# A change to a kernel

A Trainium2 kernel in Tile. Each change is traced through the code before it is run; then its result is given, and at the end why.

## The inputs

From the reference program:

~~~python
kernel_name = 'mk_adj_ffn_d2_adj_256_383f1e'
~~~

The reference program's inputs, by name, type and shape:

~~~text
x: float32 [3327, 256]
adj: int32 [3327, 3327]
L0_gnn_W: float32 [256, 256]
L0_gnn_b: float32 [256]
L0_ffn_gate_w: float32 [256, 16]
L0_ffn_gate_b: float32 [16]
L0_ffn_w1: float32 [16, 256, 512]
L0_ffn_w2: float32 [16, 256, 512]
L0_ffn_w3: float32 [16, 512, 256]
L1_gnn_W: float32 [256, 256]
L1_gnn_a: float32 [512]
L1_ffn_router_w1: float32 [256, 128]
L1_ffn_router_b1: float32 [128]
L1_ffn_router_w2: float32 [128, 6]
L1_ffn_router_b2: float32 [6]
L1_ffn_expert_w1: float32 [6, 256, 256]
L1_ffn_expert_b1: float32 [6, 256]
L1_ffn_expert_w2: float32 [6, 256, 256]
L1_ffn_expert_b2: float32 [6, 256]
L1_ffn_expert_w3: float32 [6, 256, 256]
L1_ffn_expert_b3: float32 [6, 256]
~~~

## The kernel

This version passes the check below. Parts that the changes do not touch are left out, as marked.

~~~python
from contextlib import ExitStack, contextmanager, nullcontext
import concourse.bass as bass
import concourse.tile as tile
from concourse import mybir
from concourse.ap import dram_disjoint_views
from concourse.masks import make_identity, make_upper_triangular
from concourse._compat import with_exitstack
F32 = mybir.dt.float32
I32 = mybir.dt.int32
BF16 = mybir.dt.bfloat16
F32R = mybir.dt.float32r
DRAM = bass.MemoryType.DRAM
AF = mybir.ActivationFunctionType
OP = mybir.AluOpType
AX = mybir.AxisListType
PSUM = bass.MemoryType.PSUM
P = 128
# ... lines 18 to 46 left out
):
    nc = tc.nc
    N, D = x.shape
    E0, _, H0 = ffn0_w1.shape
    E1, _, H1 = ffn1_w1.shape
    RH = router_w1.shape[1]
    KD = D // P
    NT = -(-N // P)
    NP = NT * P
    NF = N // P
    BT = 4
    CHUNKS = [list(range(t, min(t + BT, NT))) for t in range(0, NT, BT)]
    GRAPH = [CHUNKS[:3]]
    while sum(map(len, GRAPH)) < len(CHUNKS):
        c = sum(map(len, GRAPH))
        GRAPH.append(CHUNKS[c : c + (2 if len(CHUNKS) - c > 2 else 1)])
    DL = D - 1
    assert RH == P and D == KD * P
    def rows(t):
        return min(P, N - t * P)
# ... lines 67 to 73 stand in the diff
    MASK = len(GRAPH[0]) * BT * P
    NE = sum(map(len, GRAPH[0]))
# ... lines 76 to 82 stand in the diff
    assert EARLY1 < LATE1 and len(LOW) >= len(GRAPH[0])
    LATE0 = USUAL0 - 8
# ... lines 85 to 90 stand in the diff
    work = ctx.enter_context(tc.tile_pool(name="work", bufs=2))
    ps_mm = ctx.enter_context(tc.tile_pool(name="ps_mm", bufs=2, space=PSUM))
    ps_c = [ctx.enter_context(tc.tile_pool(name=f"ps_{c}", bufs=2, space=PSUM)) for c in range(3)]
    xs = keep.tile([P, NT, D], F32, name="xs")
    hd = dram.tile([NP, D], F32, name="hd")
    lists = [
        dram.tile([E * NP + 2 * P, 3], I32, name=f"list{i}") for i, E in enumerate((E0, E1))
    ]
    views = [dram_disjoint_views(li[:, :], 2 * NT) for li in lists]
    hd_of = dram_disjoint_views(hd[:, :], 2)
    xd = dram.tile([NP + P, D], F32, name="xd")
    xd_of = dram_disjoint_views(xd[:, :], 2)
    xe = dram.tile([NP + P, D], F32, name="xe")
    zd = dram.tile([2 * NP, D], F32, name="zd")
    *zviews, zd_low = dram_disjoint_views(zd[:, :], 2 * SLOTS1 + 1)
    def row_bc(v, name, t=None):
        n = v.shape[0]
        t = const.tile([P, n], F32, name=name) if t is None else t
        nc.scalar.dma_start(t, bass.AP(tensor=v.tensor, offset=v.offset, ap=[[0, P], [1, n]]))
# ... lines 110 to 118 left out
    ones = const.tile([P, P], F32, name="ones")
    nc.vector.memset(ones, 1.0)
    ones_h = const.tile([P, P], BF16, name="ones_h")
# ... lines 122 to 124 left out
    def iota(name, shape, pattern, base, mult, dtype=F32):
# ... lines 126 to 129 left out
    later = []
    rev = iota("rev", [P, BT, E0], [[0, BT], [-1, E0]], E0, 0)
    start_e = iota("start_e", [P, BT, E0], [[0, BT], [NP, E0]], 0, 0)
    def slot_numbers(name, size, back):
        t = const.tile([P, 4], F32, name=name)
        nc.gpsimd.iota(t[:, 0:2], pattern=[[-back, 2]], base=0, channel_multiplier=1, allow_small_or_imprecise_dtypes=True)
        nc.gpsimd.iota(t[:, 2:3], pattern=[[0, 1]], base=0, channel_multiplier=size, allow_small_or_imprecise_dtypes=True)
        later.append(lambda: nc.vector.tensor_scalar(t[:, 3:4], t[:, 0:1], float(back), None, op0=OP.is_lt))
        return t
    slot_p = slot_numbers("slot_p", P, 2)
    slot_p1 = slot_numbers("slot_p1", S1, 3)
    odd = const.tile([P, 1], F32, name="odd")
    nc.gpsimd.iota(odd.bitcast(I32), pattern=[[0, 1]], base=0, channel_multiplier=1)
    halves = const.tile([P, 2], F32, name="halves")
    def halves_later():
        nc.vector.tensor_scalar(odd.bitcast(I32), odd.bitcast(I32), 1, None, op0=OP.bitwise_and)
# ... lines 146 to 151 stand in the diff
        nc.gpsimd.iota(where, pattern=[[P, NT], [0, 2], [0, 3]], base=0, channel_multiplier=1)
        wheres.append(where)
    nc.gpsimd.iota(wheres[1][:, :, :, 0], pattern=[[2 * P, NT], [1, 2]], base=0, channel_multiplier=2)
    none = const.tile([P, 1], F32, name="none")
    some = const.tile([P, 1], F32, name="some")
    def none_later():
        nc.vector.tensor_scalar(none, slot_p[:, 0:1], float(N - NF * P), None, op0=OP.is_ge)
        nc.vector.tensor_scalar(some, none, -1.0, 1.0, op0=OP.mult, op1=OP.add)
        nc.vector.tensor_scalar(none, none, float(FAR), None, op0=OP.mult)
    later.append(none_later)
    small = {}
    def operands():
        for i, w in enumerate((gnn0_wt, gnn1_w)):
            small[f"w{i}"] = (by_chunk(w, f"w{i}t", w0[1][i][:, :, :D]), row_bc(w[DL, :], f"w{i}r", w0[1][i][:, 0, D : 2 * D]))
        small["gw"], small["gb"] = by_chunk(gate_w, "gw"), row_bc(gate_b, "gb")
        small["a"] = row_bc(gnn1_a[D:], "a_bc")
        small["rw1"] = by_chunk(router_w1, "rw1")
        small["rb1"] = const.tile([P, 1], F32, name="rb1")
        nc.scalar.dma_start(small["rb1"], router_b1.rearrange("(p o) -> p o", o=1))
        small["rw2"] = const.tile([P, E1], F32, name="rw2")
# ... lines 172 to 175 left out
    def free_places():
        spare = [w.rearrange("p a b -> p (a b)" if len(w.shape) == 3 else "p a b c -> p (a b c)") for w in w0[0]]
        for i, li in enumerate(lists):
# ... lines 179 to 187 left out
            for t, to, base, step in pieces:
                nc.gpsimd.memset(t, 0)
                at = t[:, :, 0]
# ... lines 191 to 202 left out
    last = {}
    under_way = {"list": [], "slot": []}
    def few_under_way(kind, ins):
        names = under_way[kind]
        if len(names) >= 4:
            tc.add_manual_dep(ins.ins, names[-4], mybir.DependencyInfo(mybir.DependencyClass.Sync, mybir.DependencyReason.DATA))
        names.append(ins.ins.name)
        return ins
    def rsqrt(v, n):
        r = work.tile([P, BT], F32, name="ln_rstd")[:, :n]
        nc.vector.tensor_scalar(r.bitcast(I32), v.bitcast(I32), 1, None, op0=OP.arith_shift_right)
# ... lines 214 to 221 left out
    def norm(ts, gpsimd=False):
        n = len(ts)
        st = work.tile([P, BT, 6], F32, name="ln_st")
# ... lines 225 to 242 left out
    def dispatch(blk, logits, E, rows_of, seen, second_softmax):
        n, t0 = len(blk), blk[0]
        def col(name):
            return work.tile([P, BT], F32, name=name)[:, :n]
        def full(name):
            return work.tile([P, BT, E0], F32, name=name)[:, :n, :E]
# ... lines 249 to 259 left out
        v, hot = [], []
# ... lines 261 to 280 left out
        nc.vector.tensor_tensor(took, hot[0], hot[1], op=OP.add)
# ... lines 282 to 284 left out
        ps = ps_mm.tile([P, 512], F32, name="mm")
# ... lines 286 to 291 left out
        at = full("t_at")
        nc.vector.tensor_tensor(at, pos, start_e[:, :n, :E], op=OP.add)
        sums = work.tile([P, E0], BF16, name="t_sums")[:, :E]
        with nc.allow_low_precision("counts up to the number of tiles"):
            nc.vector.tensor_reduce(sums, took.rearrange("p t e -> p e t"), AX.X, OP.add)
        if not second_softmax and t0 <= HEAD[-1][-1] < t0 + n:
            head = work.tile([P, E0], BF16, name="t_head", bufs=1)
            with nc.allow_low_precision("counts up to the number of tiles"):
                nc.vector.tensor_reduce(head, took[:, : HEAD[-1][-1] + 1 - t0, :].rearrange("p t e -> p e t"), AX.X, OP.add)
            nc.vector.tensor_tensor(seen_head, seen, head, op=OP.add)
        nc.vector.tensor_tensor(seen, seen, sums, op=OP.add)
        if second_softmax and blk is LOW[-1]:
            nc.vector.tensor_copy(seen_low, seen)
        idx = work.tile([P, 2, BT], I32, name="t_idx")
        for i in range(2):
            nc.vector.tensor_tensor(hot[i], hot[i], at, op=OP.mult)
            nc.vector.tensor_reduce(v[i], hot[i], AX.X, OP.add)
            if blk[-1] >= NF:
                nc.vector.tensor_scalar(v[i][:, n - 1 :], v[i][:, n - 1 :], none, None, op0=OP.max)
# ... lines 311 to 322 stand in the diff
        if low is not None:
            nc.tensor.matmul(ps[:, E : 2 * E], ones_h, low, start=True, stop=True)
        def small(name, w=E, dtype=F32):
# ... lines 326 to 332 stand in the diff
        if mixed:
            nc.vector.tensor_copy(d.rearrange(by_turn, h=2), nt.rearrange(by_half, h=2))
        else:
            nc.vector.tensor_copy(d[:, :E], nt)
        if taken is not None:
            nc.vector.tensor_tensor(d[:, :E], d[:, :E], taken, op=OP.subtract)
        if low is not None:
            lim = small("s_lim", G)
            for i in range(G // E):
                nc.vector.tensor_tensor(lim[:, i * E : (i + 1) * E], ps[:, E : 2 * E], start_e[:, 0, :E], op=OP.add)
        if finals:
            at0 = small("s_at0", G)
            nc.vector.scalar_tensor_tensor(at0[:, :E], taken, float(size), start_e[:, 0, :E], op0=OP.mult, op1=OP.add)
            nc.vector.tensor_scalar(d[:, E:], d[:, :E], 1.0, None, op0=OP.min)
            nc.vector.tensor_tensor(d[:, :E], d[:, :E], d[:, E:], op=OP.subtract)
            nc.vector.scalar_tensor_tensor(at0[:, E:], d[:, :E], float(size), at0[:, :E], op0=OP.mult, op1=OP.add)
        nc.vector.tensor_tensor_scan(end, ones[:, :G], d, 0.0, op0=OP.mult, op1=OP.add)
        le, hot, es = small("s_le", G + 1), small("s_hot", G), small("s_es", 2)
        number, place = slot_p[:, 0:2], slot_p[:, 2:3]
# ... lines 352 to 387 left out
        second = small("s_second", 2)
# ... lines 389 to 396 left out
        if first:
            own = small("s_own")
            nc.vector.tensor_copy(own, d)
        nc.vector.tensor_tensor(d, end, d, op=OP.subtract)
        if first:
            had = small("s_had")
            if mixed:
                nc.vector.tensor_scalar(had, end, end[:, E - 1 : E], float(first), op0=OP.subtract, op1=OP.add)
            else:
                nc.vector.tensor_scalar(had, d, -1.0, float(first), op0=OP.mult, op1=OP.add)
            nc.vector.tensor_scalar(had, had, 0.0, None, op0=OP.max)
            nc.vector.tensor_tensor(had, had, own, op=OP.min)
            if mixed:
                nc.vector.tensor_copy(own.rearrange(by_half, h=2), had.rearrange(by_turn, h=2))
                had = own
        if taken is not None and not finals:
            nc.vector.tensor_tensor(d, d, taken, op=OP.subtract)
        if mixed:
            nc.vector.scalar_tensor_tensor(d.rearrange(by_turn, h=2), end.rearrange(by_turn, h=2), float(size),
                                           start_e[:, 0, :E].rearrange(by_half, h=2), op0=OP.mult, op1=OP.add)
        else:
            nc.vector.scalar_tensor_tensor(d, d, -float(size), at0 if finals else start_e[:, 0, :E], op0=OP.mult, op1=OP.add)
        nc.vector.tensor_tensor(hot, hot, d, op=OP.mult)
# ... lines 420 to 426 stand in the diff
        if low is not None:
            bad = work.tile([P, 1], BF16, name="s_bad", bufs=1)
            nc.vector.tensor_scalar(at, at, place, second[:, 0:1], op0=OP.add, op1=OP.is_lt)
            nc.vector.tensor_scalar(bad, slot_p[:, 0:1], float(late), at, op0=OP.is_ge, op1=OP.mult)
            early["bad"] = bad
# ... lines 432 to 437 stand in the diff
        nc.vector.tensor_tensor(table[:, 3:4], table[:, 3:4], ps[:, 0:1], op=OP.add)
        nc.vector.tensor_scalar(table[:, 3:4], table[:, 3:4], 1.0, None, op0=OP.min)
        nc.vector.tensor_scalar(table[:, 4:5], table[:, 3:4], -1.0, 1.0, op0=OP.mult, op1=OP.add)
    def asked(table, s):
        with in_order(), ExitStack() as behind:
            for name in ("slot", "dve", "act", "pool"):
                behind.enter_context(tc.issue_after(last[name].ins))
            _, (is_one,) = nc.values_load_multi_w_load_instructions(table[s : s + 1, 3:4], min_val=0, max_val=1, bass_reorder=False)
            tc.mark_branch_hint_location(f"more{s}", "LikelyTaken", [e.engine for e in (nc.tensor, nc.vector, nc.scalar, nc.gpsimd, nc.sync)])
        return is_one, f"more{s}"
    @contextmanager
    def more(is_one, label):
        last.clear()
        under_way["slot"].clear()
        with tc.If(is_one > 0, label=label, preferred_fallthrough_block=True):
            yield
        last.clear()
        under_way["slot"].clear()
    def in_order():
        return tc.issue_after(last["who"].ins) if "who" in last else nullcontext()
    def expert(table, s, E):
        with in_order():
            return (nc.sync.value_load(table[s : s + 1, 0:1], min_val=0, max_val=E - 1),
                    nc.sync.value_load(table[s : s + 1, 2:3], min_val=0, max_val=1))
    def load(tile_, source, which):
        e, new = which
        last["who"] = nc.sync.dma_start(tile_, source(bass.ds(e, 1)), cond=new, bounds_check="skip_entire_dma")
    def places(table, s, E, rows_of, size):
        who = io.tile([P, size // P, 3], I32, name="who", bufs=16)
        with in_order():
# ... lines 468 to 473 stand in the diff
        for h in range(n):
            last["pool"] = nc.gpsimd.indirect_dma_start(
                out=xg[:, h, :], out_offset=None, in_=of,
                in_offset=bass.IndirectOffsetOnAxis(ap=who[:, h, 1:2], axis=0),
            )
            if n > 1:
                few_under_way("slot", last["pool"])
        return xg
    def bank(c, shape):
        return ps_c[c].tile(shape, F32, name=f"acc{c}") if c >= 0 else ps_mm.tile(shape, F32, name="mm")
    def turned(xg, c):
        n = xg.shape[1]
        ps = bank(c, [P, KD, n * P])
        with tc.issue_after(last["slot"].ins) if "slot" in last else nullcontext():
            for h in range(n):
                for k in range(KD):
                    nc.tensor.transpose(ps[:, k, h * P : (h + 1) * P], xg[:, h, k:D:KD], ident)
# ... lines 491 to 501 stand in the diff
            last["z"] = nc.gpsimd.indirect_dma_start(
                out=zviews[n * s + h], out_offset=bass.IndirectOffsetOnAxis(ap=who[:, h, 0:1], axis=0),
                in_=y[:, h, :], in_offset=None, bounds_check=2 * NP - 1, oob_is_err=False,
            )
            few_under_way("slot", last["z"])
            if s < LATE1:
                z_ready.append(last["z"].ins.name)
    def weight(who, h):
        return who.bitcast(F32)[:, h, 2:3]
    z_ready = []
    def results(blk, zp, low=None, z=None):
        n, t0 = len(blk), blk[0]
        z = zp.tile([P, BT, 2, D], F32, name="z") if z is None else z
        of, case = (zd, {}) if low is None else (zd_low, dict(cond=low, bounds_check="skip_entire_dma"))
        ins = nc.sync.dma_start(z[:, :n], of[2 * t0 * P : 2 * (t0 + n) * P, :].rearrange("(t p k) d -> p t k d", p=P, k=2), **case)
        if low is not None:
            for name in z_ready:
                tc.add_manual_dep(ins.ins, name, mybir.DependencyInfo(mybir.DependencyClass.Sync, mybir.DependencyReason.DATA))
# ... lines 520 to 524 left out
    def stored(engine, blk, z):
        full = [t for t in blk if t < NF]
# ... lines 527 to 529 left out
        for lo, hi in last_rows() if blk[-1] >= NF else ():
# ... lines 531 to 555 left out
        mask = group_tile(big, F32R, "big", g, ce)
# ... lines 557 to 560 left out
    def extended(w, r, name, pool):
        t = pool.tile([P, KD, D + 1], F32, name=name)
        nc.vector.tensor_tensor(t[:, :, :D], w, r[:, None, :].to_broadcast([P, KD, D]), op=OP.subtract)
        nc.vector.memset(t[:, : KD - 1, D:], 0.0)
        nc.vector.tensor_scalar(t[:, KD - 1, D:], slot_p[:, 0:1], float(P - 1), None, op0=OP.is_equal)
        return t
    def store(blk):
        to, x_ = stream([t for t in blk if t < NF], of_chunk(xd_of, blk))
        with tc.issue_after(last["h"].ins):
            nc.scalar.dma_start(to, x_)
            for lo, hi in last_rows() if blk[-1] >= NF else ():
                nc.scalar.dma_start(xd_of[1][NF * P + lo : NF * P + hi, :], xs[lo:hi, NF, :])
    def in_turn(those):
        now, those = those[:2], those[2:]
        while now:
            for i, one in enumerate(list(now)):
                try:
                    next(one)
                    yield
                except StopIteration:
                    now.remove(one)
# ... lines 582 to 591 stand in the diff
        return groups + ([[NF]] if NF < NT else [])
# ... lines 593 to 599 stand in the diff
                    r = rows(t)
                    ps = ps_mm.tile([P, D + 1], F32, name="mm")
                    for k in range(KD):
                        nc.tensor.matmul(ps[:r], aT[:, k, i * P : i * P + r], wx[:, k, :],
                                         start=(k == 0), stop=(k == KD - 1))
                    rden = work.tile([P, 1], F32, name="rden", bufs=4)
                    nc.vector.reciprocal(rden[:r], ps[:r, D:])
                    update(t, r, ps, rden)
                    if i == 1:
                        yield
                yield
                h = norm(blk)
                if name == "0":
                    store(blk)
                nc.scalar.dma_start(of_chunk(hd_of, blk)[t0 * P : (t0 + n) * P, :].rearrange("(t p) d -> p t d", p=P), h[:, :n, :])
                yield
                hT = tmp.tile([P, KD, BT * P], F32, name="aT")
                for k in range(KD):
                    ps = ps_mm.tile([P, BT * P], F32, name="mm")
# ... lines 619 to 623 left out
            post, left = iter(()), 0
            head = ready[0][0] if ready else 0
            ready = ready or [[t] for t in CHUNKS[0][:2]] + [CHUNKS[0][2:]] + CHUNKS[1:]
            for b, block in enumerate(GRAPH):
# ... lines 628 to 668 left out
                for c, blk in enumerate(block):
                    w = min(BT * P, (block[-1][-1] + 1) * P - block[c][0] * P, N - block[c][0] * P)
                    aT = tmp.tile([P, KD, BT * P], F32, name="aT")
# ... lines 672 to 674 left out
                post, left = in_turn([finish(*p) for p in parts]), steps * len(parts)
# ... lines 676 to 678 left out
        ps = ps_mm.tile([P, BT * P], F32, name="mm")
# ... lines 680 to 686 left out
    seen0 = keep.tile([P, E0], BF16, name="seen0")
    nc.vector.memset(seen0, 0.0)
    seen_head = keep.tile([P, E0], BF16, name="seen_head")
# ... lines 690 to 692 left out
    def prepare0(y, g):
        full = [t for t in g if t < NF]
# ... lines 695 to 707 left out
            last["lo"] = nc.vector.tensor_tensor(y[:, t, 1, :DL], h[:, i, :DL], y[:, t, 0, :DL].bitcast(F32),
                                                 op=OP.subtract)
# ... lines 710 to 732 left out
            ps = ps_mm.tile([P, KD, P], F32, name="mm")
# ... lines 734 to 745 left out
    def operands_early():
        with tc.issue_after(last["h"].ins):
            operands()
        with tc.issue_after(last["lo"].ins):
            for do in later:
                do()
    class Later:
        def __init__(self, i):
            self.i = i
        def __getitem__(self, at):
            return wx[self.i][at]
    NC0 = H0 // P
    stage = ctx.enter_context(ExitStack())
    io = stage.enter_context(tc.tile_pool(name="io", bufs=3))
    wts = stage.enter_context(tc.tile_pool(name="wts", bufs=1))
    w0 = [
        (
            wts.tile([P, KD, H0], F32, name=f"w1_{b}"),
            wts.tile([P, KD, H0], F32, name=f"w2_{b}"),
            wts.tile([P, NC0 // 2, 2, D], F32, name=f"w3_{b}"),
        )
# ... lines 767 to 772 stand in the diff
            who[s] = places(early["table"], s, E0, lists[0], P)
    WB, BB = 3 * 2 * H1, 3 * 2 * H1 + D
    w1d = dram.tile([E1, P, BB + 2 * 2], F32, name="w1d")
    packs = []
    for e in range(E1):
        packs += [(w1d[e, :, i * 2 * H1 : (i + 1) * 2 * H1], w[e].rearrange("(p k) h -> p (k h)", k=2))
                  for i, w in enumerate((ffn1_w1, ffn1_w2, ffn1_w3))]
        packs += [(w1d[e, :, WB:BB], bass.AP(tensor=ffn1_b3.tensor, offset=ffn1_b3.offset + e * D, ap=[[0, P], [1, D]]))]
        packs += [(w1d[e, :, BB + 2 * i : BB + 2 * i + 2], b[e].rearrange("(p c) -> p c", c=2))
                  for i, b in enumerate((ffn1_b1, ffn1_b2))]
    assert 4 * 3 >= len(REST)
    for t in range(0, NT + 1, 6):
# ... lines 785 to 804 stand in the diff
        if s >= EARLY0 + 4 and packs:
            with tc.issue_after(silu.ins):
                nc.scalar.dma_start(*packs.pop(0))
        last["silu"], last["hid"] = silu, nc.vector.tensor_mul(hid, hid, ps[1])
# ... lines 809 to 844 stand in the diff
                xT[s + 1] = turned(xg[s + 1], 1 if s + 1 < EARLY0 else -1)
            if first <= s < end:
                hid[s] = hidden0(s, xT.pop(s))
            if not first and s == end - 1:
                spare = const.tile([P, 1], F32, name="spare")
# ... lines 850 to 859 stand in the diff
    def loaded1(g):
        of, x_ = stream(g, xd)
        with in_order():
            nc.sync.dma_start(x_, of)
    def added1(g):
        of, x_ = stream(g, xe)
        nc.gpsimd.dma_start(x_, of, accum_op=OP.add)
    def weighted1(y, g, h):
        n = len(g)
        er = work.tile([P, BT], F32, name="er")
        for i in range(n):
            prod = work.tile([P, D], F32, name="upd")
            nc.vector.scalar_tensor_tensor(prod, h[:, i, :], 1.0, wx["a"], op0=OP.mult, op1=OP.mult,
                                           accum_out=er[:, i : i + 1])
        w = work.tile([P, BT], F32, name="w")
# ... lines 875 to 877 left out
        nc.vector.tensor_tensor(cols[:, :, 1, DL], w[:, :n], cols[:, :, 0, DL].bitcast(F32), op=OP.subtract)
# ... lines 879 to 887 left out
    def head1(i):
# ... lines 889 to 894 left out
        if i in (4, 5, 6, 7):
            with tc.issue_after(last["silu"].ins), tc.issue_after(last["hid"].ins):
                if i % 2 == 0:
                    early["h"] = norm(HEAD[i // 2 - 2])
                else:
                    weighted1(pools1[0], HEAD[i // 2 - 2], early["h"])
    def graph1_ahead(i):
        with in_order():
            a = load_adj(pools1[1], GRAPH[0], groups_of(GRAPH[0])[i])
        if i < AHEAD:
            ahead1[1][0, i] = mask_of(a, pools1[2], GRAPH[0], groups_of(GRAPH[0])[i], 0.0, OP.not_equal)
        else:
            ahead1[0][0, i] = a
    slots0(0, USUAL0)
    assert not packs
    with more(*early["more"]):
        slots0(USUAL0, SLOTS0)
        for g in HEAD:
# ... lines 913 to 918 stand in the diff
        nc.vector.tensor_scalar(slope[:r], rden[:r], LEAKY_SLOPE, None, op0=OP.mult)
        nc.scalar.activation(o[:r], ps[:r, :D], AF.Copy, scale=slope[:r])
        nc.vector.scalar_tensor_tensor(o[:r], ps[:r, :D], rden[:r], o[:r], op0=OP.mult, op1=OP.max)
# ... lines 922 to 928 stand in the diff
        nc.scalar.activation(rh[:, : n * P], ps[:, : n * P], AF.Relu, bias=small["rb1"])
        yield
        logits = choose(n, [rh], [small["rw2"]], E1, small["rb2"])
        yield
        yield from dispatch(blk, logits, E1, views[1], seen1, True)
        yield
    stage = ctx.enter_context(ExitStack())
    NC1 = H1 // P
    io = stage.enter_context(tc.tile_pool(name="io1", bufs=2))
    wts = stage.enter_context(tc.tile_pool(name="wts1", bufs=1))
    w1s = [wts.tile([P, BB + 2 * 2], F32, name=f"v_{b}") for b in range(3)]
    def routed1():
        early["table"], early["had"] = slot_table(E1, seen1, S1, slot_p1, first=EARLY1)
        for s in range(EARLY1):
            who[s] = places(early["table"], s, E1, lists[1], S1)
    def weights1(s, i):
        return w1s[s % 3][:, i * 2 * H1 : (i + 1) * 2 * H1].rearrange("p (k h) -> p k h", k=2)
    def layer1(s, i, src):
        ps = bank(2 if s < EARLY1 or i == 0 else 1, [P, NC1, S1])
        dst = io.tile([P, NC1, S1], F32, name=f"h{i}")
        w = weights1(s, i)
        for c in range(NC1):
            for k in range(2):
                ins = nc.tensor.matmul(ps[:, c, :], w[:, k, c : H1 : NC1], src[:, k, :], start=(k == 0), stop=(k == 1))
                if i == 1:
                    last["slot"] = ins
            last["act"] = nc.scalar.activation(dst[:, c, :], ps[:, c, :], AF.Relu,
                                 bias=w1s[s % 3][:, BB + 2 * i + c : BB + 2 * i + c + 1])
        return dst
    def out1(s, who, h2):
        ps = bank(1 if s < EARLY1 else 0, [P, 2, D])
        w = weights1(s, 2)
        for h in range(2):
            for c in range(NC1):
# ... lines 963 to 969 stand in the diff
    who = {}
    graph("1", prepare1, 0.0, OP.not_equal, wx[1], update1, after1, 8, routed1, pools=pools1, ahead=ahead1, ready=list(REST))
    graph1.close()
    table1 = slot_table(E1, seen1, S1, slot_p1, taken=early["had"], low=seen_low, late=LATE1 - EARLY1, finals=True)
    def table1_of(s):
        return (early["table"], s) if s < EARLY1 else (table1, s - EARLY1)
    xg, xT, h1, h2, zs = {}, {}, {}, {}, {}
    def slots1(first, end):
        for s in range(first - 3, end + 1):
            if first <= s - 1 < end:
                out1(s - 1, who[s - 1], h2.pop(s - 1))
            if first <= s + 2 < end:
                load(w1s[(s + 2) % 3], lambda e: w1d[e].rearrange("o p w -> p (o w)"), expert(*table1_of(s + 2), E1))
            known = EARLY1 if s < EARLY1 - 2 else end
            for i in range(max(who, default=-1) + 1, min(s + 5, known)):
                who[i] = places(*table1_of(i), E1, lists[1], S1)
            for i in range(max(xg, default=-1) + 1, min(s + 4, known)):
                xg[i] = rows_in(who[i], hd_of[0][: NE * P, :] if i < EARLY1 else hd[:, :])
            if first <= s < end:
                h2[s] = layer1(s, 1, h1.pop(s))
            if first <= s + 1 < end:
                h1[s + 1] = layer1(s + 1, 0, xT.pop(s + 1))
            if first <= s + 2 < end:
# ... lines 993 to 999 stand in the diff
                with in_order():
                    early["low"] = nc.sync.value_load(table1_of(USUAL1)[0][USUAL1 - EARLY1 : USUAL1 - EARLY1 + 1, 4:5], min_val=0, max_val=1)
            if not first and s == LATE1 + 2:
                early["more"] = asked(*table1_of(USUAL1))
            if not first and 0 <= s - LATE1 < len(LOW):
                results(LOW[s - LATE1], tail, early["low"], zs[s - LATE1])
            if not first and 0 <= s - LATE1 - 2 < len(LOW):
                summed(LOW[s - LATE1 - 2], zs[s - LATE1 - 2])
                stored(nc.sync, LOW[s - LATE1 - 2], zs.pop(s - LATE1 - 2))
    tail = ctx.enter_context(tc.tile_pool(name="tail", bufs=len(CHUNKS)))
    slots1(0, USUAL1)
    with more(*early["more"]):
        slots1(USUAL1, SLOTS1)
# ... lines 1013 to 1032 left out
def kernel(**inputs):
# ... lines 1034 to 1038 left out
    for name, source, transposed in _INS:
# ... lines 1040 to 1042 left out
        args.append(nc.dram_tensor(f"in_{name}", a.shape, mybir.dt.from_np(a.dtype), kind="ExternalInput").ap())
    shape = np.asarray(inputs["x"]).shape
    args.append(nc.dram_tensor("out_x", shape, F32, kind="ExternalOutput").ap())
# ... lines 1046 to 1049 left out
~~~

## The check

Each version is built for the chip and then run in the instruction-level simulator with its race detector on. The run must end, and the outputs must be finite and agree with the reference within bounds. A version can fail by a data race, a semaphore race, a deadlock, NaN or inf, wrong values, a read of memory that it has not written, or a refusal by the build. The simulator fills memory that was never written with NaN and refuses most reads of bytes that still belong to an earlier tile. Tile gives a tile its slot at its first write; tiles of one tag take their slots in the order in which the code first writes them, while other ready work may be reordered; a deadlock over slots is found when the kernel is built.

## Change 1, to the kernel above

~~~diff
--- before.py
+++ after.py
@@ -67,7 +67,9 @@
     def last_rows():
         n = N - NF * P
         return [(lo, hi) for lo, hi in ((0, n // 16 * 16), (n // 16 * 16, n)) if lo < hi]
-    SLOTS0 = (2 * N - E0) // P + E0
+    H = P // 2
+    FULL0 = 2 * N // P
+    HALVES0 = max((2 * N - E0) // H + E0 - 2 * FULL0, E0)
     S1 = 2 * P
     SLOTS1 = (2 * N - E1) // S1 + E1
     FAR = 1 << 20
@@ -76,7 +78,8 @@
     assert NE <= NF
     EARLY0 = -(-(2 * NE * P - E0 * (P - 1)) // P)
     EARLY1 = -(-(2 * NE * P - E1 * (S1 - 1)) // S1)
-    USUAL0 = min(SLOTS0, int(2 * N / P + E0 / 2 + (E0 / 12) ** 0.5))
+    PAIRS0 = min(-(-HALVES0 // 2), -(-(int(2 * N / H + E0 / 2 + (E0 / 12) ** 0.5) - 2 * FULL0) // 2))
+    USUAL0 = FULL0 + PAIRS0
     USUAL1 = min(SLOTS1, int(2 * N / S1 + E1 / 2 + (E1 / 12) ** 0.5))
     LATE1 = USUAL1 - E1
     LOW = CHUNKS[: 4 * len(CHUNKS) // 7]
@@ -85,6 +88,11 @@
     HEAD = [CHUNKS[0], CHUNKS[1][: BT // 2]]
     REST = [list(range(t, min(t + 2, NT))) for t in range(HEAD[-1][-1] + 1, NT, 2)]
     assert 2 * EARLY0 < LATE0
+    PAIR_AT = [2 * EARLY0 + 4 + (LATE0 - 2 * EARLY0 - 4) * k // PAIRS0 for k in range(PAIRS0)]
+    PAIR_AT += range(USUAL0, USUAL0 + -(-HALVES0 // 2) - PAIRS0)
+    SLOTS0 = PAIR_AT[-1] + 1 if len(PAIR_AT) > PAIRS0 else USUAL0
+    def full0(s):
+        return s - sum(p < s for p in PAIR_AT)
     const = ctx.enter_context(tc.tile_pool(name="const", bufs=1))
     keep = ctx.enter_context(tc.tile_pool(name="keep", bufs=1))
     dram = ctx.enter_context(tc.tile_pool(name="dram", bufs=1, space=DRAM))
@@ -146,6 +154,22 @@
         nc.vector.tensor_copy(odd, odd.bitcast(I32))
         nc.vector.tensor_scalar(halves, slot_p[:, 0:2], odd, 0.5, op0=OP.subtract, op1=OP.mult)
     later.append(halves_later)
+    slot_h = const.tile([P, 4], F32, name="slot_h")
+    half_i = const.tile([P, 2], F32, name="half_i")
+    odd_h, halves_h = const.tile([P, 1], F32, name="odd_h"), const.tile([P, 2], F32, name="halves_h")
+    def slot_h_later():
+        t = work.tile([P, 2], I32, name="s_odd", bufs=1)
+        nc.vector.tensor_copy(half_i, slot_p[:, 0:1].to_broadcast([P, 2]))
+        nc.vector.tensor_copy(half_i[:, 1:2], odd)
+        nc.vector.tensor_scalar(slot_h[:, 0:1], half_i[:, 0:1], odd, 0.5, op0=OP.subtract, op1=OP.mult)
+        nc.vector.tensor_scalar(slot_h[:, 0:1], slot_h[:, 0:1], float(FULL0 - EARLY0), None, op0=OP.add)
+        nc.vector.tensor_scalar(slot_h[:, 1:2], slot_h[:, 0:1], -2.0, None, op0=OP.add)
+        nc.vector.memset(slot_h[:, 2:], 1.0)
+        nc.vector.tensor_copy(t[:, 0:1], slot_h[:, 0:1])
+        nc.vector.tensor_scalar(t[:, 0:1], t[:, 0:1], 1, None, op0=OP.bitwise_and)
+        nc.vector.tensor_copy(odd_h, t[:, 0:1])
+        nc.vector.tensor_scalar(halves_h, slot_h[:, 0:2], odd_h, 0.5, op0=OP.subtract, op1=OP.mult)
+    later.append(slot_h_later)
     wheres = []
     for i in range(2):
         where = const.tile([P, NT, 2, 3], I32, name=f"where{i}")
@@ -311,12 +335,13 @@
             nc.vector.tensor_copy(idx[:, i, :n], v[i])
         for j in range(n):
             for i in range(2):
-                few_under_way("list", nc.gpsimd.indirect_dma_start(
+                last["list"] = few_under_way("list", nc.gpsimd.indirect_dma_start(
                     out=rows_of[2 * (t0 + j) + i],
                     out_offset=bass.IndirectOffsetOnAxis(ap=idx[:, i, j : j + 1], axis=0),
                     in_=where[:, t0 + j, i, :], in_offset=None, bounds_check=E * NP - 1, oob_is_err=False,
                 ))
-    def slot_table(E, seen, size, slot_p, first=None, taken=None, two=False, low=None, late=None, finals=False):
+    def slot_table(E, seen, size, slot_p, first=None, taken=None, two=False, low=None, late=None, finals=False,
+                   odd=odd, halves=halves, up=None):
         G = 2 * E if finals else E
         ps = ps_mm.tile([P, 512], F32, name="mm")
         nc.tensor.matmul(ps[:, :E], ones_h, seen, start=True, stop=True)
@@ -326,7 +351,7 @@
             return work.tile([P, w], dtype, name=name + ("e" if first else ""), bufs=1)
         end, d = small("s_end", G), small("s_d", G)
         nt = small("s_nt", E, I32)
-        nc.vector.tensor_scalar(nt, ps[:, :E], float(0 if first else size - 1), None, op0=OP.add)
+        nc.vector.tensor_scalar(nt, ps[:, :E], float(0 if first else size - 1 if up is None else up), None, op0=OP.add)
         nc.vector.tensor_scalar(nt, nt, size.bit_length() - 1, None, op0=OP.arith_shift_right)
         mixed = bool(first) and E == E0
         by_half, by_turn = "p (h e) -> p e h", "p (e h) -> p e h"
@@ -420,7 +445,7 @@
         at = small("s_at", 1)
         nc.vector.tensor_reduce(at, hot, AX.X, OP.add)
         nc.vector.scalar_tensor_tensor(at, le[:, G:], float(E * NP), at, op0=OP.mult, op1=OP.add)
-        out = small("s_out", 5, I32)
+        out = small("s_out" if odd is not odd_h else "s_outh", 5, I32)
         nc.vector.tensor_scalar(out[:, 3:4], le[:, G:], -1.0, 1.0, op0=OP.mult, op1=OP.add)
         nc.vector.tensor_copy(out[:, 0:1], es[:, 0:1])
         nc.vector.tensor_scalar(out[:, 1:2], at, place, float(E * NP), op0=OP.add, op1=OP.min)
@@ -432,6 +457,45 @@
         nc.vector.tensor_scalar(at, es[:, 0:1], es[:, 1:2], None, op0=OP.not_equal)
         nc.vector.tensor_tensor(out[:, 2:3], at, slot_p[:, 3:4], op=OP.max)
         return (out, had) if first else out
+    def halves_table(E, seen, taken):
+        of_full = slot_table(E, seen, P, slot_h, taken=taken, two=True, odd=odd_h, halves=halves_h, up=H - 1)
+        ps = ps_mm.tile([P, 512], F32, name="mm")
+        nc.tensor.matmul(ps[:, :E], ones_h, seen, start=True, stop=True)
+        def small(name, w=E, dtype=F32):
+            return io.tile([P, w], dtype, name="h_" + name, bufs=1)
+        full, own, n = small("full"), small("own"), small("n", E, I32)
+        for t, more_, bits in ((own, H - 1, 6), (full, H - 1, 7)):
+            nc.vector.tensor_scalar(n, ps[:, :E], float(more_), None, op0=OP.add)
+            nc.vector.tensor_scalar(n, n, bits, None, op0=OP.arith_shift_right)
+            nc.vector.tensor_copy(t, n)
+        assert H == 64
+        nc.vector.scalar_tensor_tensor(own, full, -2.0, own, op0=OP.mult, op1=OP.add)
+        left, k = small("left", 1), small("k", 1)
+        end, le, hot = small("end"), small("le", E + 1), small("hot")
+        nc.vector.tensor_tensor(hot, full, taken, op=OP.subtract)
+        nc.vector.tensor_reduce(left, hot, AX.X, OP.add)
+        nc.vector.tensor_scalar(left, left, -float(FULL0 - EARLY0), 0.0, op0=OP.add, op1=OP.max)
+        nc.vector.scalar_tensor_tensor(k, left, -2.0, half_i[:, 0:1], op0=OP.mult, op1=OP.add)
+        nc.vector.tensor_tensor_scan(end, ones[:, :E], own, 0.0, op0=OP.mult, op1=OP.add)
+        nc.vector.memset(le[:, 0:1], 1.0)
+        nc.vector.tensor_scalar(le[:, 1:], end, k, None, op0=OP.is_le)
+        e, at, is_full, of = small("e", 1), small("at", 1), small("is_full", 1), small("of", 2)
+        nc.vector.tensor_reduce(e, le[:, 1:], AX.X, OP.add)
+        nc.vector.tensor_scalar(e, e, float(E - 1), None, op0=OP.min)
+        nc.vector.tensor_tensor(hot, le[:, :E], le[:, 1:], op=OP.subtract)
+        nc.vector.scalar_tensor_tensor(full, full, float(P), start_e[:, 0, :E], op0=OP.mult, op1=OP.add)
+        nc.vector.tensor_tensor(hot, hot, full, op=OP.mult)
+        nc.vector.tensor_reduce(at, hot, AX.X, OP.add)
+        nc.vector.scalar_tensor_tensor(at, le[:, E:], float(E * NP), at, op0=OP.mult, op1=OP.add)
+        nc.vector.tensor_scalar(is_full, k, 0.0, None, op0=OP.is_lt)
+        nc.vector.tensor_copy(of, of_full[:, 0:2])
+        nc.vector.scalar_tensor_tensor(of[:, 1:2], half_i[:, 1:2], float(H), of[:, 1:2], op0=OP.mult, op1=OP.add)
+        out = small("out", 5, I32)
+        for i, t in enumerate((e, at)):
+            nc.vector.tensor_tensor(of[:, i : i + 1], of[:, i : i + 1], t, op=OP.subtract)
+            nc.vector.scalar_tensor_tensor(out[:, i : i + 1], of[:, i : i + 1], is_full, t, op0=OP.mult, op1=OP.add)
+        nc.vector.tensor_scalar(out[:, 3:4], le[:, E:], -1.0, 1.0, op0=OP.mult, op1=OP.add)
+        return out
     def or_any(table, bad):
         ps = ps_mm.tile([P, 512], F32, name="mm")
         nc.tensor.matmul(ps[:, 0:1], ones_h, bad, start=True, stop=True)
@@ -468,6 +532,15 @@
             at = nc.sync.value_load(table[s : s + 1, 1:2], min_val=0, max_val=E * NP)
         last["who"] = nc.sync.dma_start(who, rows_of[bass.ds(at, size), :].rearrange("(h p) w -> p h w", p=P))
         return who
+    def half_places(table, h, E, rows_of):
+        who = io.tile([P, 1, 3], I32, name="who", bufs=16)
+        second = io.tile([H, 3], I32, name="second", bufs=8)
+        for i in range(2):
+            with in_order():
+                at = nc.sync.value_load(table[h + i : h + i + 1, 1:2], min_val=0, max_val=E * NP)
+            for t in (who[i * H : (i + 1) * H, 0, :], second)[: i + 1]:
+                last["who"] = nc.sync.dma_start(t, rows_of[bass.ds(at, H), :])
+        return who, second
     def rows_in(who, of):
         n = who.shape[1]
         xg = io.tile([P, n, D], F32, name="xg", bufs=5 if n == 1 else 3)
@@ -491,11 +564,14 @@
         xT = io.tile([P, KD, n * P], F32, name="xT")
         nc.scalar.copy(xT, ps)
         return xT
-    def rows_added(who, y, to):
-        nc.gpsimd.indirect_dma_start(
-            out=to, out_offset=bass.IndirectOffsetOnAxis(ap=who[:, 0, 0:1], axis=0),
-            in_=y, in_offset=None, compute_op=OP.add,
-        )
+    def rows_added(s, who, y, to):
+        with tc.issue_after(last["list"].ins) if 2 <= s < EARLY0 else nullcontext():
+            for lo, hi in ((0, H), (H, P)) if s in PAIR_AT else ((0, P),):
+                at = seconds.pop(s)[:, 0:1] if lo else who[:hi, 0, 0:1]
+                nc.gpsimd.indirect_dma_start(
+                    out=to, out_offset=bass.IndirectOffsetOnAxis(ap=at, axis=0),
+                    in_=y[lo:hi, :], in_offset=None, compute_op=OP.add,
+                )
     def rows_out(s, who, y):
         n = who.shape[1]
         for h in range(n):
@@ -582,10 +658,12 @@
                     now += those[:1]
                     those = those[1:]
     AHEAD = 3
+    tmps = {}
     def graph_pools(name, st):
         y = st.enter_context(tc.tile_pool(name=f"y{name}", bufs=1, side="right")).tile([P, NT, 2, D], F32R, name=f"y{name}")
-        return y, *(st.enter_context(tc.tile_pool(name=f"{n}{name}", bufs=b, side="right"))
-                    for n, b in (("adjs", AHEAD), ("big", AHEAD), ("tmp", 4)))
+        return y, *(st.enter_context(tc.tile_pool(name=f"{n}{name}", bufs=AHEAD, side="right")) for n in ("adjs", "big"))
+    def graph_tmp(name, st):
+        return st.enter_context(tc.tile_pool(name=f"tmp{name}", bufs=4 + int(name), side="right"))
     def groups_of(block):
         group = MASK // columns(block)[3]
         groups = [list(range(g, min(g + group, NF))) for g in range(0, NF, group)]
@@ -593,7 +671,8 @@
     def graph(name, prepare, value, op, wx, update, after, steps, routed, between=None, pools=None, ahead=(), ready=None):
         adj_ahead, masks_ahead = ahead or ({}, {})
         with ExitStack() as st:
-            y, adjs, big, tmp = pools or graph_pools(name, st)
+            y, adjs, big, tmp = pools or (*graph_pools(name, st), graph_tmp(name, st))
+            tmps[name] = tmp
             def finish(blk, aT):
                 n, t0 = len(blk), blk[0]
                 for i, t in enumerate(blk):
@@ -767,6 +846,7 @@
         for b in range(2)
     ]
     early = {}
+    seconds = {}
     def routed0():
         early["table"], early["had"] = slot_table(E0, seen0, P, slot_p, first=EARLY0)
         for s in range(EARLY0):
@@ -785,20 +865,30 @@
         n = min(6, NT + 1 - t)
         packs.insert(0, (xe[t * P : (t + n) * P, :].rearrange("(t p) d -> p t d", p=P),
                          zrow[:, None, :].to_broadcast([P, n, D])))
+    wp = []
+    hidden_of = lambda w, e: w[e].rearrange("o (p k) h -> p (o k) h", k=KD)
+    out_of = lambda w, e: w[e].rearrange("o (a p b) d -> p (o a) b d", p=P, b=2)
+    def weights0(s):
+        return wp if s in PAIR_AT else [w0[full0(s) % 2]] * 2
     def load0_hidden(s, which):
         for i, w in enumerate((ffn0_w1, ffn0_w2)):
-            load(w0[s % 2][i], lambda e: w[e].rearrange("o (p k) h -> p (o k) h", k=KD), which)
+            load(weights0(s)[0][i], lambda e: hidden_of(w, e), which)
     def load0_out(s, which):
-        load(w0[s % 2][2], lambda e: ffn0_w3[e].rearrange("o (a p b) d -> p (o a) b d", p=P, b=2), which)
+        load(weights0(s)[0][2], lambda e: out_of(ffn0_w3, e), which)
+    def load0_half(p, i, j):
+        with in_order():
+            e = nc.sync.value_load(early["halves"][2 * p + j : 2 * p + j + 1, 0:1], min_val=0, max_val=E0 - 1)
+        last["who"] = nc.sync.dma_start(wp[j][i], (hidden_of if i < 2 else out_of)((ffn0_w1, ffn0_w2, ffn0_w3)[i], bass.ds(e, 1)))
     def hidden0(s, xT):
         ps = []
-        for w in w0[s % 2][:2]:
+        for i in range(2):
             q = bank(2 if s < EARLY0 or s % 2 else 1, [P, NC0, P])
             for c in range(NC0):
-                for k in range(KD):
-                    h0 = (c // 2) * 2 * P + c % 2
-                    nc.tensor.matmul(q[:, c, :], w[:, k, h0 : h0 + 2 * P - 1 : 2], xT[:, k, :],
-                                     start=(k == 0), stop=(k == KD - 1))
+                h0 = (c // 2) * 2 * P + c % 2
+                for j, (lo, hi) in enumerate(((0, H), (H, P)) if s in PAIR_AT else ((0, P),)):
+                    for k in range(KD):
+                        nc.tensor.matmul(q[:, c, lo:hi], weights0(s)[j][i][:, k, h0 : h0 + 2 * P - 1 : 2], xT[:, k, lo:hi],
+                                         start=(k == 0), stop=(k == KD - 1))
             ps.append(q)
         hid = io.tile([P, NC0, P], F32, name="hid", bufs=2)
         silu = nc.scalar.activation(hid, ps[0], AF.Silu)
@@ -809,36 +899,42 @@
         last["act"], last["dve"] = last["silu"], last["hid"]
         return hid
     def out0(s, who, hid):
-        w3 = w0[s % 2][2]
         ps = bank(1 if s < EARLY0 else 0, [P, 512])
         for c in range(NC0):
-            last["slot"] = nc.tensor.matmul(ps[:, :D], hid[:, c, :], w3[:, c // 2, c % 2, :],
-                                            start=(c == 0), stop=(c == NC0 - 1))
+            for j, (lo, hi) in enumerate(((0, H), (H, P)) if s in PAIR_AT else ((0, P),)):
+                last["slot"] = nc.tensor.matmul(ps[lo:hi, :D], hid[:, c, lo:hi], weights0(s)[j][2][:, c // 2, c % 2, :],
+                                                start=(c == 0), stop=(c == NC0 - 1))
         y = io.tile([P, D], F32, name="y", bufs=4)
         nc.vector.tensor_scalar(y, ps[:, :D], weight(who, 0), None, op0=OP.mult)
-        rows_added(who, y, xd_of[0] if s < EARLY0 else xd if s < LATE0 else xe)
+        rows_added(s, who, y, xd_of[0] if s < EARLY0 else xd if s < LATE0 else xe)
     who = {}
     graph("0", prepare0, 1.0, OP.is_equal, Later(0), update0, after0, 7, routed0, (operands_early, derived, derived_late))
-    table0 = slot_table(E0, seen0, P, slot_p, taken=early["had"], two=True, low=seen_head, late=LATE0 - EARLY0)
+    table0 = slot_table(E0, seen0, P, slot_p, taken=early["had"], two=True, low=seen_head, late=full0(LATE0) - EARLY0, up=H - 1)
     def table0_of(s):
-        return (early["table"], s) if s < EARLY0 else (table0, s - EARLY0)
+        return (early["table"], s) if s < EARLY0 else (table0, full0(s) - EARLY0)
     xg, xT, hid, which = {}, {}, {}, {}
     def slots0(first, end):
         for s in range(first - 4, end + 1):
             if not first and s >= 2 * EARLY0 and s % 5 == 0 and s // 5 - AHEAD_AT < 2 * AHEAD:
                 graph1_ahead(s // 5 - AHEAD_AT)
+            if not first and s == EARLY0 + 3:
+                with tc.issue_after(last["hid"].ins):
+                    early["halves"] = halves_table(E0, seen0, early["had"])
             if not first and s == 2 * EARLY0:
-                or_any(table0, early["bad"])
+                or_any(early["halves"], early["bad"])
             if not first and s == end - 4:
-                early["more"] = asked(*table0_of(end))
-            if first <= s + 1 < end:
+                early["more"] = asked(early["halves"], 2 * PAIRS0)
+            if first <= s + 1 < end and s + 1 not in PAIR_AT:
                 which[s + 1] = expert(*table0_of(s + 1), E0)
                 load0_hidden(s + 1, which[s + 1])
-            if first <= s < end:
+            if first <= s < end and s not in PAIR_AT:
                 load0_out(s, which.pop(s))
             known = EARLY0 if s < EARLY0 - 3 else end
             for i in range(max(who, default=-1) + 1, min(s + 6, known)):
-                who[i] = places(*table0_of(i), E0, lists[0], P)
+                if i in PAIR_AT:
+                    who[i], seconds[i] = half_places(early["halves"], 2 * PAIR_AT.index(i), E0, lists[0])
+                else:
+                    who[i] = places(*table0_of(i), E0, lists[0], P)
             for i in range(max(xg, default=-1) + 1, min(s + 5, known)):
                 xg[i] = rows_in(who[i], hd_of[0][: NE * P, :] if i < EARLY0 else hd[:, :])
             if first <= s + 1 < end:
@@ -850,10 +946,20 @@
                 nc.scalar.activation(spare, half[:, 0:1], AF.Exp, bias=hid[s][:, 0, 0:1], scale=0.0)
             if first <= s - 1:
                 out0(s - 1, who[s - 1], hid.pop(s - 1))
+            for p, at in enumerate(PAIR_AT):
+                if first <= at < end:
+                    then = PAIR_AT[p - 1] if p and PAIR_AT[p - 1] >= first else max(first - 1, at - 5)
+                    for n in range(6):
+                        if s == (then + n * (at - 1 - then) // 4 if n < 4 else max(at - 1, then + 1)):
+                            load0_half(p, n // 2, n % 2)
             if not first:
                 head1(s - LATE0)
     graph1 = ctx.enter_context(ExitStack())
     pools1 = graph_pools("1", graph1)
+    halves_ = ExitStack()
+    wph = halves_.enter_context(tc.tile_pool(name="wph", bufs=1, side="right"))
+    wp += [[wph.tile([P, KD, H0], F32, name=f"p1_{b}"), wph.tile([P, KD, H0], F32, name=f"p2_{b}"),
+            wph.tile([P, NC0 // 2, 2, D], F32, name=f"p3_{b}")] for b in range(2)]
     ahead1 = {}, {}
     AHEAD_AT = -(-2 * EARLY0 // 5)
     assert 5 * (AHEAD_AT + 2 * AHEAD) < USUAL0
@@ -913,6 +1019,8 @@
             added1(g)
             weighted1(pools1[0], g, norm(g))
     stage.close()
+    halves_.close()
+    pools1 += graph_tmp("1", graph1),
     def update1(t, r, ps, rden):
         o = work.tile([P, D], F32, name="upd")
         slope = work.tile([P, 1], F32, name="slope", bufs=4)
@@ -922,7 +1030,7 @@
         nc.vector.tensor_tensor(xs[:r, t, :], xs[:r, t, :], o[:r], op=OP.add)
     def after1(blk, hT):
         n = len(blk)
-        rh = work.tile([P, BT * P], F32, name="rh")
+        rh = tmps["1"].tile([P, KD, BT * P], F32, name="aT")[:, 0, :]
         ps = ps_mm.tile([P, BT * P], F32, name="mm")
         for k in range(KD):
             nc.tensor.matmul(ps[:, : n * P], small["rw1"][:, k, :], hT[:, k, : n * P], start=(k == 0), stop=(k == KD - 1))
@@ -963,7 +1071,7 @@
                 nc.tensor.matmul(ps[:, h, :], h2[:, c, h * P : (h + 1) * P], w[:, c, :],
                                  start=(c == 0), stop=(c == NC1 - 1))
         y = io.tile([P, 2, D], F32, name="y", bufs=4)
-        last["dve"] = nc.vector.tensor_tensor(y, ps, w1s[s % 3][:, None, WB:BB].to_broadcast([P, 2, D]), op=OP.add)
+        last["dve"] = last["y"] = nc.vector.tensor_tensor(y, ps, w1s[s % 3][:, None, WB:BB].to_broadcast([P, 2, D]), op=OP.add)
         for h in range(2):
             nc.vector.tensor_scalar(y[:, h, :], y[:, h, :], weight(who, h), None, op0=OP.mult)
         rows_out(s, who, y)
@@ -993,7 +1101,8 @@
                 xT[s + 2] = turned(xg[s + 2], 1 if s + 2 < EARLY1 else -1)
             if not first and 0 <= s - LATE1 + len(LOW) < len(LOW):
                 z = zs[s - LATE1 + len(LOW)] = tail.tile([P, BT, 2, D], F32, name="z")
-                nc.vector.memset(z, 0.0)
+                with tc.issue_after(last["y"].ins):
+                    nc.vector.memset(z, 0.0)
             if not first and s == LATE1 - 4:
                 or_any(table1, early["bad"])
             if not first and s == LATE1 - 2:
~~~

### Trace

1. The diff in order.
 - Constants: `FULL0`, `HALVES0`, `PAIRS0`, `PAIR_AT`, `full0`.
 - New const tiles `slot_h`, `half_i`, `odd_h`, `halves_h`, filled by a `later` function.
 - `last["list"]`; `slot_table` gains `odd`, `halves`, `up` and the tag `s_outh`.
 - New `halves_table`, on `io` tags `h_*` and two `mm` banks.
 - `half_places` with tags `who` and `second`; `rows_added` splits pair slots.
 - The pool `tmp` is split out, and tmp1 gets five buffers.
 - `weights0`, `load0_half`, and split matmuls in `hidden0` and `out0`.
 - The schedule in `slots0`, the pool `wph`, `rh` moved to tag `aT`, and an order on the `z` memset.

2. Arithmetic of the split. `table0` has `up=H - 1`, so an expert of count c gets (c+63)>>7 full slots. For c=128m+r, r=1..64 gives m full, and r=65..127 gives m+1. In `halves_table`, `own` is (c+63)>>6 minus 2*full: one for r=1..64, else zero. Every row is therefore covered once. Full tiles beyond `FULL0` give `left`, and `k` = row − 2*left sends the first 2*left rows to `of_full`.

3. Row selection by hand. With left=0 and k=0, `le[:, 1:]` is 1 where `end` <= 0, so `hot` is one at the first expert whose cumulative halves exceed k. `at` becomes 128*full+e*NP, the remainder. Past the last half all `le` are 1, `hot` is zero and `at` is E*NP, inside a list of E*NP+2P rows with 64 read. For k<0, `hot` picks expert 0, a finite value, and the `is_full` blend replaces it. When `is_full` is 0 the +64 on `of` is multiplied away, so the E*NP load limit holds.

4. Is `slot_h`'s column 2 wrong? `nc.vector.memset(slot_h[:, 2:], 1.0)` sets what `slot_table` first calls `place`, which in `slot_p` is p*size. Taken alone this would give a bad address in `of_full`. But `two=True` also passes `odd` and `halves`, the numbers of an interleaved order, under which an address cannot come from p*size directly. The lines that use `halves` (352 to 387) are left out, so whether `place` is replaced there is not shown. It matters only when `left` > 0. This stays a residual doubt.

5. New const tiles: who writes first? `slot_h_later` is appended after `halves_later`, so `odd` is already 0 or 1 in fp32 when copied to `half_i`. `slot_h[:, 0:1]` is (p−odd)/2 plus an integer, exact in int32 for the `bitwise_and`. All four columns are written. In `halves_table`'s `out`, column 2 stays unwritten and column 4 comes from `or_any`; the readers use columns 0, 1 and 3 only.

6. Tag lifetimes. `slot_table` keeps tags at `bufs=1`. `table0` lives in `s_out` while `of_full` takes `s_outh`, so no live table is evicted; `had` sits under an "e"-suffixed tag that no later call touches before E1's. `early["bad"]` is written only with `low`, and `halves_table` passes none, so its tile survives until `or_any`.

7. When does `early["halves"]` exist? It is made at s=EARLY0+3. The first use is by `half_places` for i=2*EARLY0+4 at s=2*EARLY0−1, and by `load0_half` at then=at−5, the same s. That needs EARLY0 >= 4. EARLY0 is about 2*NE minus E0: with NE=12 and E0=16, (3072−2032)/128 rounds up to 9, so s=12 precedes s=17. E0 is 16 by the listed shape of `L0_ffn_w1`.

8. Weight loads for pairs. For p>0, `then` is the previous pair slot. Its `hidden0` stands earlier in iteration s=then than the load, so the new w1 and w2 overwrite after their reads in program order, and Tile adds the WAR waits. w3 loads at max(at−1, then+1); `out0(then)` runs earlier in iteration then+1. For adjacent pairs in the `more` block, at=then+1: w1 and w2 at s=then, w3 at s=at, `out0(at)` at s=at+1. The first pair there has then=first−1, inside the range starting at first−4. `expert` is skipped for pairs, and buffer `full0(s) % 2` follows the full-slot row, so the skipped-load condition still matches its buffer.

9. PSUM in `out0`. Groups j=0 and j=1 interleave over c in one bank, each with `start=(c == 0)`. The Trainium skill's PSUM page says `first_mm` clears per bank and written quadrant: rows 0-63 are quadrants 0,1 and rows 64-127 are 2,3, so neither clears the other. Output at partition 64 is a legal column tile. In `hidden0` both halves share quadrants in different columns, but each k-group finishes before the next `start`, so its cleared bits are not used again.

10. `rows_added`: could two accumulates lose an update? A token may stand in both halves under two experts. The DMA page warns that a repeated index within one DMA and overlapping accumulates both lose additions. The code issues two DMAs, each over one expert, and both write the same `to`, so Tile orders them by a wait. `second` starts at partition 0 with 64 rows, matching `y[64:128]`; `seconds.pop(s)` occurs once per pair.

11. Slots under tag `aT`. tmp1 has five. `in_turn` runs two finishes; while the third chunk's aT waits, the two active ones hold at most hT or `rh` each plus an aT that ends before hT is used. Live tiles in code order stay within five, so no request waits on a later release. `rh` is a [P, 512] view of [P, KD, 512], of the size read before.

12. Pools. `wph` opens on the right above y1, adjs1 and big1; `halves_.close()` precedes `graph_tmp("1", graph1)`, giving stack order. `pools1` becomes four items before `graph("1", ...)` unpacks it; `head1` and `graph1_ahead` use only the first three. The space total cannot be formed from printed sizes.

13. Order edges. `last["list"]` comes from list scatters traced in graph 0, before any early slot's `rows_added` has to precede them; the edge applies to 2 <= s < EARLY0. `last["y"]` is set by `out1` long before the `z` memsets, and `last["hid"]` by `hidden0` before s=EARLY0+3. Each points backward, so these edges by themselves close no cycle.

14. Late accounting. Usual pairs all lie below `LATE0` and go to `xd`; `late=full0(LATE0) - EARLY0` counts full rows. Extra pairs set column 3 of row 2*PAIRS0, which opens `more`, where HEAD is redone with `added1`.

15. Weighing. No certain fault follows. The riskiest new access is the pair slot's double accumulate, closed by the two separate DMAs in `rows_added`. The doubt left is step 4's unseen `place`, which would give wrong values, and then unformed space. The forecast is that the version passes.

Verdict before the run: it passes the check (chance of passing: 69 in 100).

### Result

The version passed the check. It also gave the right result on a Trainium2 chip.

## Why change 1 passed

A near version deadlocked:

~~~text
DeadlockException: Deadlock detected!
Tile s_le_10768 (needed by I-10779, InstMemset from kernel.py::417) is waiting for a slot of tag 's_le' (without tag= or offset=, a tile's tag is its name) of pool 'work' (bufs=1); all of that tag's slots are held by s_le_3691.
Tile s_out_3731 (needed by I-3732, InstTensorScalarPtr from kernel.py::449) is waiting for a slot of tag 's_out' (without tag= or offset=, a tile's tag is its name) of pool 'work' (bufs=1); all of that tag's slots are held by s_out_2802.
If the tiles on a line above must be live at the same time, raise bufs= for their tag or give some of them another tag.
  line 1155, in kernel: with tile.TileContext(nc) as tc:
~~~

From that version to this one:

~~~diff
--- before.py
+++ after.py
@@ -446,5 +446,5 @@
         nc.vector.tensor_reduce(at, hot, AX.X, OP.add)
         nc.vector.scalar_tensor_tensor(at, le[:, G:], float(E * NP), at, op0=OP.mult, op1=OP.add)
-        out = small("s_out", 5, I32)
+        out = small("s_out" if odd is not odd_h else "s_outh", 5, I32)
         nc.vector.tensor_scalar(out[:, 3:4], le[:, G:], -1.0, 1.0, op0=OP.mult, op1=OP.add)
         nc.vector.tensor_copy(out[:, 0:1], es[:, 0:1])
@@ -535,5 +535,5 @@
     def half_places(table, h, E, rows_of):
         who = io.tile([P, 1, 3], I32, name="who", bufs=16)
-        second = io.tile([H, 3], I32, name="second", bufs=2)
+        second = io.tile([H, 3], I32, name="second", bufs=8)
         for i in range(2):
             with in_order():
@@ -936,10 +936,4 @@
                 else:
                     who[i] = places(*table0_of(i), E0, lists[0], P)
-            for p, at in enumerate(PAIR_AT):
-                if first <= at < end:
-                    gap = at - max(first - 1, PAIR_AT[p - 1] if p else at - 5)
-                    for n in range(6):
-                        if s == at - gap + 1 + n * (gap - 1) // 6:
-                            load0_half(p, n // 2, n % 2)
             for i in range(max(xg, default=-1) + 1, min(s + 5, known)):
                 xg[i] = rows_in(who[i], hd_of[0][: NE * P, :] if i < EARLY0 else hd[:, :])
@@ -953,4 +947,10 @@
             if first <= s - 1:
                 out0(s - 1, who[s - 1], hid.pop(s - 1))
+            for p, at in enumerate(PAIR_AT):
+                if first <= at < end:
+                    then = PAIR_AT[p - 1] if p and PAIR_AT[p - 1] >= first else max(first - 1, at - 5)
+                    for n in range(6):
+                        if s == (then + n * (at - 1 - then) // 4 if n < 4 else max(at - 1, then + 1)):
+                            load0_half(p, n // 2, n % 2)
             if not first:
                 head1(s - LATE0)
~~~

The easiest place to break was `table0`, a `work` tile at `bufs=1`. It is still read through `table0_of(i)` after `halves_table` has called `slot_table` again. In this version that call writes `out = small("s_out" if odd is not odd_h else "s_outh", 5, I32)`, so both tables are live at once.

The near version had `small("s_out", 5, I32)` for both. Its message says `s_out_3731` waits while `s_out_2802` holds the only slot. Likely these are `of_full`'s table and `table0`. The wait could not end: `table0`'s later loads are queued by `in_order()` behind `half_places`, which reads `early["halves"]`, which needs `of_full`. The waiting write reads `le[:, G:]`, so `s_le_3691` stayed held, and `s_le_10768`, likely `table1`'s, waited too. The rule, from the message: tiles live together need more `bufs` or another tag.

The other differing lines are not named, and their effect was not run. By the code, the old `load0_half` could replace w3 before `out0(s - 1)` read it when pairs stood one or two slots apart. With the three adjacent pairs in the `more` block, three `second` tiles can be live, within 8 but not 2.

The trace in hindsight. Step 6 decided it: "`table0` lives in `s_out` while `of_full` takes `s_outh`". The danger it averts is a deadlock at build, not an evicted table. Step 8 closes the w3 order properly; no step counts the depth of `second`. Step 15 names the double accumulate as riskiest, whereas the run points to the tag. Step 4 rests on left-out lines and a guess about interleaving, and step 11 on left-out parts of `finish`. The result settles that the space fits; whether `left` > 0 occurred, and so step 4's `place`, is not shown.

To carry over. When a helper that writes `bufs=1` tiles gains another call, check whether an earlier call's returned tile is still read after it, and whether those reads are queued behind the new result; if so it needs its own tag or more buffers.
